# Batch 0's Q, K and V projections moved into the idle slots of the scan layer's last step, with the attention layer starting from stored results

A Trainium2 kernel in Tile, reviewed for correctness before it was run.

## The reference

~~~python
import numpy as np
import jax
import jax.numpy as jnp
def _softmax(x, axis=-1):
    return jax.nn.softmax(x, axis=axis)
def _gelu(x):
    return jax.nn.gelu(x, approximate=True)
def _silu(x):
    return jax.nn.silu(x)
def _sigmoid(x):
    return jax.nn.sigmoid(x)
def _layernorm(x, axis=-1, eps=1e-05):
    m = jnp.mean(x, axis=axis, keepdims=True)
    v = jnp.var(x, axis=axis, keepdims=True)
    return (x - m) / jnp.sqrt(v + eps)
def _scatter_add(tgt, idx, src, axis=0):
    return tgt.at[idx].add(src)
def _segment_sum(src, seg, n):
    return jax.ops.segment_sum(src, seg, n)
kernel_name = 'mk_seq_postln_d1_jaxref_r4_8a79c0'
def setup_inputs(seed: int=0):
    np.random.seed(seed)
    _w = jnp.asarray
    def _L0_attn_setup():
        import jax, jax.numpy as jnp
        import numpy as np
        from functools import partial
        B_, L_, H_, DIN_, K_, N_, R_ = (2, 512, 256, 512, 4, 16, 64)
        def _selective_scan(x, delta, A, Bm, Cm, D):
            dA = jnp.exp(jnp.einsum('bld,dn->bldn', delta, A))
            dBx = jnp.einsum('bld,bln->bldn', delta * x, Bm)
            b, l, d, n = dA.shape
            def step(z, inp):
                dA_t, dBx_t, c_t = inp
                z = dA_t * z + dBx_t
                y = jnp.einsum('bdn,bn->bd', z, c_t)
                return (z, y)
            z0 = jnp.zeros((b, d, n), x.dtype)
            _, ys = jax.lax.scan(step, z0, (jnp.moveaxis(dA, 1, 0), jnp.moveaxis(dBx, 1, 0), jnp.moveaxis(Cm, 1, 0)))
            y = jnp.moveaxis(ys, 0, 1)
            return y + x * D
        key = jax.random.key(seed)
        ks = jax.random.split(key, 9)
        s = lambda f: 1.0 / f ** 0.5
        A = jnp.tile(jnp.arange(1, N_ + 1, dtype=jnp.float32)[None, :], (DIN_, 1))
        return {'hidden_states': jax.random.normal(ks[0], (B_, L_, H_), jnp.float32), 'w_in': jax.random.normal(ks[1], (2 * DIN_, H_), jnp.float32) * s(H_), 'w_conv': jax.random.normal(ks[2], (DIN_, 1, K_), jnp.float32) * s(DIN_), 'w_xproj': jax.random.normal(ks[3], (R_ + 2 * N_, DIN_), jnp.float32) * s(DIN_), 'w_dt': jax.random.normal(ks[4], (DIN_, R_), jnp.float32) * s(R_), 'b_dt': jnp.zeros((DIN_,), jnp.float32), 'A_log': jnp.log(A), 'D': jnp.ones((DIN_,), jnp.float32), 'w_out': jax.random.normal(ks[5], (H_, DIN_), jnp.float32) * s(DIN_)}
    _L0_attn_in = _L0_attn_setup()
    def _L0_ffn_setup():
        import jax, jax.numpy as jnp
        import numpy as np
        NUM_HEADS = 16
        TOP_K = 2
        key = jax.random.key(seed)
        ks = jax.random.split(key, 5)
        B, S, D, E = (4, 512, 256, 8)
        scale = 0.02
        return {'x': jax.random.normal(ks[0], (B, S, D), dtype=jnp.float32), 'W_qkv': jax.random.normal(ks[1], (D, 3 * D), dtype=jnp.float32) * scale, 'b_qkv': jnp.zeros((3 * D,), dtype=jnp.float32), 'W_gate': jax.random.normal(ks[2], (D, E), dtype=jnp.float32) * scale, 'b_gate': jnp.zeros((E,), dtype=jnp.float32), 'W_experts': jax.random.normal(ks[3], (E, D, D), dtype=jnp.float32) * scale, 'b_experts': jnp.zeros((E, D), dtype=jnp.float32)}
    _L0_ffn_in = _L0_ffn_setup()
    _d = {'L0_attn_hidden_states': _L0_attn_in['hidden_states'], 'L0_attn_w_in': _L0_attn_in['w_in'], 'L0_attn_w_conv': _L0_attn_in['w_conv'], 'L0_attn_w_xproj': _L0_attn_in['w_xproj'], 'L0_attn_w_dt': _L0_attn_in['w_dt'], 'L0_attn_b_dt': _L0_attn_in['b_dt'], 'L0_attn_A_log': _L0_attn_in['A_log'], 'L0_attn_D': _L0_attn_in['D'], 'L0_attn_w_out': _L0_attn_in['w_out'], 'L0_ffn_W_qkv': _L0_ffn_in['W_qkv'], 'L0_ffn_b_qkv': _L0_ffn_in['b_qkv'], 'L0_ffn_W_gate': _L0_ffn_in['W_gate'], 'L0_ffn_b_gate': _L0_ffn_in['b_gate'], 'L0_ffn_W_experts': _L0_ffn_in['W_experts'], 'L0_ffn_b_experts': _L0_ffn_in['b_experts']}
    _x0 = _d['L0_attn_hidden_states']
    _d['L0_attn_hidden_states'] = jax.random.normal(jax.random.fold_in(jax.random.key(seed), 1), (8, 1024, 256), dtype=_x0.dtype)
    del _x0
    return _d
def reference(L0_attn_hidden_states, L0_attn_w_in, L0_attn_w_conv, L0_attn_w_xproj, L0_attn_w_dt, L0_attn_b_dt, L0_attn_A_log, L0_attn_D, L0_attn_w_out, L0_ffn_W_qkv, L0_ffn_b_qkv, L0_ffn_W_gate, L0_ffn_b_gate, L0_ffn_W_experts, L0_ffn_b_experts):
    def _L0_attn_ref(hidden_states, w_in, w_conv, w_xproj, w_dt, b_dt, A_log, D, w_out):
        import jax, jax.numpy as jnp
        import numpy as np
        from functools import partial
        B_, L_, H_, DIN_, K_, N_, R_ = (2, 512, 256, 512, 4, 16, 64)
        def _selective_scan(x, delta, A, Bm, Cm, D):
            dA = jnp.exp(jnp.einsum('bld,dn->bldn', delta, A))
            dBx = jnp.einsum('bld,bln->bldn', delta * x, Bm)
            b, l, d, n = dA.shape
            def step(z, inp):
                dA_t, dBx_t, c_t = inp
                z = dA_t * z + dBx_t
                y = jnp.einsum('bdn,bn->bd', z, c_t)
                return (z, y)
            z0 = jnp.zeros((b, d, n), x.dtype)
            _, ys = jax.lax.scan(step, z0, (jnp.moveaxis(dA, 1, 0), jnp.moveaxis(dBx, 1, 0), jnp.moveaxis(Cm, 1, 0)))
            y = jnp.moveaxis(ys, 0, 1)
            return y + x * D
        b, l, h = hidden_states.shape
        d_in, n = A_log.shape
        hs_res = hidden_states @ w_in.T
        hs, res = (hs_res[..., :d_in], hs_res[..., d_in:])
        xc = jnp.moveaxis(hs, 1, 2)
        xc = jax.lax.conv_general_dilated(xc, w_conv, window_strides=(1,), padding=[(K_ - 1, 0)], dimension_numbers=('NCH', 'OIH', 'NCH'), feature_group_count=d_in)
        hs = jax.nn.silu(jnp.moveaxis(xc, 1, 2))
        A = -jnp.exp(A_log)
        x_dbl = hs @ w_xproj.T
        dt, Bm, Cm = (x_dbl[..., :R_], x_dbl[..., R_:R_ + n], x_dbl[..., R_ + n:])
        delta = jax.nn.softplus(dt @ w_dt.T + b_dt)
        y = _selective_scan(hs, delta, A, Bm, Cm, D)
        y = y * jax.nn.silu(res)
        return y @ w_out.T
    def _L0_ffn_ref(x, W_qkv, b_qkv, W_gate, b_gate, W_experts, b_experts):
        import jax, jax.numpy as jnp
        import numpy as np
        NUM_HEADS = 16
        TOP_K = 2
        B, S, D = x.shape
        H = NUM_HEADS
        hd = D // H
        E = W_gate.shape[-1]
        qkv = (x @ W_qkv + b_qkv).reshape(B, S, 3, H, hd)
        q, k, v = (qkv[:, :, 0], qkv[:, :, 1], qkv[:, :, 2])
        attn = jnp.einsum('bqhd,bkhd->bhqk', q, k) / jnp.sqrt(jnp.asarray(hd, x.dtype))
        attn = jax.nn.softmax(attn, axis=-1)
        attn_out = jnp.einsum('bhqk,bkhd->bqhd', attn, v).reshape(B, S, D)
        gate = jax.nn.softmax(x @ W_gate + b_gate, axis=-1)
        top_g, top_i = jax.lax.top_k(gate, TOP_K)
        combine = jnp.sum(jax.nn.one_hot(top_i, E, dtype=x.dtype) * top_g[..., None], axis=2)
        expert_out = jnp.einsum('bsd,edf->bsef', x, W_experts) + b_experts
        moe_out = jnp.einsum('bsef,bse->bsf', expert_out, combine)
        return attn_out + moe_out
    x = L0_attn_hidden_states
    x = _layernorm(x + _L0_attn_ref(x, L0_attn_w_in, L0_attn_w_conv, L0_attn_w_xproj, L0_attn_w_dt, L0_attn_b_dt, L0_attn_A_log, L0_attn_D, L0_attn_w_out), axis=-1)
    x = _layernorm(x + _L0_ffn_ref(x, L0_ffn_W_qkv, L0_ffn_b_qkv, L0_ffn_W_gate, L0_ffn_b_gate, L0_ffn_W_experts, L0_ffn_b_experts), axis=-1)
    return x
_drawn_inputs = setup_inputs
def setup_inputs(seed=0):
    import zlib
    import numpy as np
    out = dict(_drawn_inputs(seed))
    spreads = {'L0_attn_b_dt': (0.0, 2.0),
     'L0_attn_D': (1.0, 0.6),
     'L0_ffn_b_qkv': (0.0, 0.1),
     'L0_ffn_b_gate': (0.0, 0.1),
     'L0_ffn_b_experts': (0.0, 0.329)}
    factors = {'L0_attn_w_xproj': 8.0,
     'L0_attn_w_dt': 8.0,
     'L0_attn_A_log': 28.819,
     'L0_ffn_W_qkv': 5.679}
    for name, (base, spread) in spreads.items():
        noise = np.random.default_rng([zlib.crc32(name.encode()), seed]).standard_normal(out[name].shape)
        drawn = base * np.exp(spread * noise) if base else spread * noise
        out[name] = jnp.asarray(drawn.astype(out[name].dtype))
    for name, factor in factors.items():
        out[name] = (out[name] * factor).astype(out[name].dtype)
    return out
~~~

## The kernel before

This version passed the check below.

~~~python
from contextlib import ExitStack
import concourse.bass as bass
import concourse.tile as tile
from concourse import mybir
from concourse._compat import with_exitstack
from concourse.masks import make_identity
F32 = mybir.dt.float32
F32R = mybir.dt.float32r
AF = mybir.ActivationFunctionType
ALU = mybir.AluOpType
AX = mybir.AxisListType
PSUM = bass.MemoryType.PSUM
DRAM = bass.MemoryType.DRAM
P = 128
H = 256
DIN = 512
NS = 16
R = 64
KC = 4
CH = DIN // P
HK = H // P
LT = 512
NH = 16
HD = 16
NE = 8
EPS = 1e-5
def step(gen):
    if gen is not None:
        next(gen, None)
def drain(gen):
    if gen is not None:
        for _ in gen:
            pass
SLOTS = """
ph1 e12 ph2 e13 ph3 e14 e15 po0
po1 po2 po3 - - pc0 pc1 -
- - - yt0 yt1 pr0 pr1 pg
- - - - - pc2 pc3 -
- px0 px1 - e0 pd0 pd1 gt
- e1 bi0 e2 bi1 pd2 pd3 e3
- e4 e5 e6 - pr2 pr3 e7
- e8 e9 pt0 pt1 e10 e11 ph0
""".split()
@with_exitstack
def scan_moe_layer(
    ctx, tc, ident, x, w_in, w_conv, w_x, w_dt, b_dt, a_log, d_skip, w_out, sel, rep,
    w_gate, b_gate, w_exp, b_exp, acc, x2T,
):
    nc = tc.nc
    NB, L, _ = x.shape
    NSTEP = L // LT
    TT = LT // P
    NM, NR, ND = 4, 4, 32
    ORDER = (0, 2, 1, 3)
    wp = ctx.enter_context(tc.tile_pool(name="s_w", bufs=1))
    p1 = ctx.enter_context(tc.tile_pool(name="s_1", bufs=1))
    p2 = ctx.enter_context(tc.tile_pool(name="s_2", bufs=2))
    p5 = ctx.enter_context(tc.tile_pool(name="s_5", bufs=5))
    p6 = ctx.enter_context(tc.tile_pool(name="s_6", bufs=6))
    ps_y = ctx.enter_context(tc.tile_pool(name="s_psy", bufs=1, space=PSUM))
    ps_a = ctx.enter_context(tc.tile_pool(name="s_psa", bufs=3, space=PSUM))
    ps_b = ctx.enter_context(tc.tile_pool(name="s_psb", bufs=1, space=PSUM))
    ps_m = ctx.enter_context(tc.tile_pool(name="s_psm", bufs=3, space=PSUM))
    dp = ctx.enter_context(tc.tile_pool(name="s_dram", bufs=2, space=DRAM))
    steps = [(b, s) for b in range(NB) for s in range(NSTEP)]
    NSTEPS, QUADS = len(steps), CH * 4
    K = NSTEPS * QUADS
    work = [{} for _ in steps]
    quads = {}
    def load_x(i, tag):
        b, s = steps[i]
        pool = p1 if tag == "xp" else p2
        t = work[i][tag] = pool.tile([P, TT, H], F32, tag=tag, name=f"{tag}_{b}_{s}")
        nc.sync.dma_start(t, x[b, s * LT : (s + 1) * LT, :].rearrange("(t p) h -> p t h", p=P))
    load_x(0, "xp")
    wi = wp.tile([P, HK, 2 * DIN], F32, name="wi")
    nc.sync.dma_start(wi, w_in.rearrange("(k p) d -> p k d", p=P))
    wc = wp.tile([P, CH, NR], F32, name="wc")
    nc.sync.dma_start(wc, w_conv)
    sl = wp.tile([P, ND], F32, name="sl")
    nc.sync.dma_start(sl, sel)
    wx = wp.tile([P, CH, R + 48], F32, name="wx")
    nc.vector.memset(wx, 0.0)
    wxr = w_x.rearrange("(c p) r -> p c r", p=P)
    nc.sync.dma_start(wx[:, :, 0 : R + NS], wxr[:, :, 0 : R + NS])
    nc.sync.dma_start(wx[:, :, R + 32 : R + 48], wxr[:, :, R + NS : R + 2 * NS])
    wd = wp.tile([R, DIN], F32, name="wd")
    nc.sync.dma_start(wd, w_dt)
    bd = wp.tile([P, CH], F32, name="bd")
    nc.sync.dma_start(bd, b_dt)
    dd = wp.tile([P, CH], F32, name="dd")
    nc.sync.dma_start(dd, d_skip)
    am = wp.tile([P, CH, 4, NR], F32, name="am")
    nc.sync.dma_start(am.rearrange("p c g r -> p (c g r)"), a_log)
    wo = wp.tile([P, CH, H], F32, name="wo")
    nc.sync.dma_start(wo, w_out.rearrange("(c p) h -> p c h", p=P))
    rp = wp.tile([R + NS, 2, P], F32, name="rp")
    nc.sync.dma_start(rp[R : R + NS].rearrange("n g p -> n (g p)"), rep)
    cw = wp.tile([P, CH, NR, ND], F32, name="cw")
    for c in range(CH):
        for r in range(NR):
            nc.vector.tensor_scalar_mul(cw[:, c, r, :], sl, wc[:, c, r : r + 1])
    amf = am.rearrange("p c g r -> p (c g r)")
    nc.scalar.activation(amf, amf, AF.Exp)
    nc.vector.tensor_scalar_mul(amf, amf, -1.0)
    dg = wp.tile([P, CH, P], F32, name="dg")
    for c in range(CH):
        nc.vector.tensor_scalar_mul(dg[:, c, :], ident, dd[:, c : c + 1])
    half = wp.tile([P, TT], F32, name="half")
    nc.gpsimd.memset(half, -0.5)
    zero = wp.tile([P, KC - 1], F32, name="zero")
    nc.gpsimd.memset(zero, 0.0)
    wg = wp.tile([P, HK, NE], F32, name="wg")
    nc.sync.dma_start(wg, w_gate.rearrange("(k p) e -> p k e", p=P))
    bg = wp.tile([1, NE], F32, name="bg")
    nc.sync.dma_start(bg, b_gate.unsqueeze(0))
    one = wp.tile([1, P], F32, name="one")
    nc.gpsimd.memset(one, 1.0)
    be = wp.tile([NE, H], F32, name="be")
    nc.sync.dma_start(be, b_exp)
    we = wp.tile([P, HK, NE, H], F32, name="we")
    lower = wp.tile([P, NE, NE], F32, name="lower")
    nc.gpsimd.memset(lower, 1.0)
    nc.gpsimd.affine_select(
        out=lower, in_=lower, compare_op=ALU.is_gt, fill=0.0, base=0,
        pattern=[[1, NE], [-1, NE]], channel_multiplier=0,
    )
    state = wp.tile([P, CH, 4, NR], F32, name="state")
    def bank(name):
        return ps_m.tile([P, LT], F32, tag="mm", name=name)
    def transposed(name, xt, k):
        pt = bank(name)
        for t in range(TT):
            nc.tensor.transpose(pt[:, t * P : (t + 1) * P], xt[:, t, k * P : (k + 1) * P], ident)
        return pt
    def unit_pt(i, k):
        o = work[i]
        pt = transposed(f"pt_{i}_{k}", o["xp"], k)
        if k == 0:
            o["xT"] = p1.tile([P, HK, LT], F32, tag="xT", name=f"xT_{i}")
        yield 2, lambda: nc.scalar.copy(o["xT"][:, k, :], pt)
    def project(name, i, col):
        pr = bank(name)
        for k in range(HK):
            nc.tensor.matmul(pr, wi[:, k, col : col + P], work[i]["xT"][:, k, :], start=(k == 0), stop=(k == HK - 1))
        return pr
    def load_taps(i, c):
        b, s = steps[i]
        t = work[i]["hx", c] = p2.tile([P, NR, LT], F32, tag="hx", name=f"hx_{i}_{c}")
        src = work[i]["hd", c].rearrange("(r d) t -> d r t", d=ND)
        for k in range(KC):
            nc.sync.dma_start(t[ND * k : ND * k + ND], src[:, :, s * LT + k : s * LT + k + LT])
    def unit_ph(i, c):
        b, s = steps[i]
        o = work[i]
        ph = project(f"ph_{i}_{c}", i, c * P)
        hd = work[i - 1]["hd", c] if s else dp.tile([P, KC - 1 + L], F32, tag=f"hd{c}", name=f"hd_{b}_{c}")
        o["hd", c] = hd
        def read():
            hs = p2.tile([P, LT], F32, tag="hs", name=f"hs_{i}_{c}")
            nc.scalar.copy(hs, ph)
            if s == 0:
                nc.sync.dma_start(hd[:, 0 : KC - 1], zero)
            nc.sync.dma_start(hd[:, KC - 1 + s * LT : KC - 1 + (s + 1) * LT], hs)
            if c < 2:
                load_taps(i, c)
        yield 2, read
    def unit_pc(i, c):
        o = work[i]
        pc = o["pc", c] = bank(f"pc_{i}_{c}")
        hx = o.pop(("hx", c))
        for r in range(NR):
            nc.tensor.matmul(pc[ND * r : ND * r + ND, :], cw[:, c, r, :], hx[:, r, :], start=True, stop=True)
        if c < 2:
            load_taps(i, c + 2)
        def read():
            for d in (c - 1, c):
                o["u", d] = p6.tile([P, LT], F32, tag="u", name=f"u_{i}_{d}")
                nc.scalar.activation(o["u", d], o.pop(("pc", d)), AF.Silu)
        if c % 2:
            yield 2, read
    def unit_px(i, j):
        o = work[i]
        if j == 0:
            o["px"] = bank(f"px_{i}")
        px = o["px"]
        for c in (2 * j, 2 * j + 1):
            nc.tensor.matmul(px[: R + 48, :], wx[:, c, :], o["u", c], start=(c == 0), stop=(c == CH - 1))
        def read():
            xd = o["xd"] = p2.tile([R + 48, LT], F32, tag="xd", name=f"xd_{i}")
            nc.scalar.copy(xd, px[: R + 48, :])
            bc = o["bc"] = dp.tile([2, NS, LT], F32, tag="bc", name=f"bc_{i}")
            for a in range(2):
                nc.sync.dma_start(bc[a], xd[R + 32 * a : R + 32 * a + NS, :])
        if j:
            yield 2, read
    def unit_pd(i, c):
        o = work[i]
        pd = o["pd", c] = bank(f"pd_{i}_{c}")
        nc.tensor.matmul(pd, wd[:, c * P : (c + 1) * P], o["xd"][0:R, :], start=True, stop=True)
        def read():
            for d in (c - 1, c):
                du = p2.tile([P, 2, LT], F32, tag="du", name=f"du_{i}_{d}")
                nc.scalar.activation(du[:, 0, :], o.pop(("pd", d)), AF.Softplus, bias=bd[:, d : d + 1])
                nc.gpsimd.tensor_mul(du[:, 1, :], du[:, 0, :], o["u", d])
                dl = o["dl", d] = dp.tile([P, 2, LT], F32, tag=f"dl{d}", name=f"dl_{i}_{d}")
                nc.sync.dma_start(dl, du)
        if c % 2:
            yield 2, read
    def unit_pr(i, c):
        o = work[i]
        o["pr", c] = project(f"pr_{i}_{c}", i, DIN + c * P)
        if c == 0:
            o["g"] = p2.tile([P, CH, LT], F32, tag="g", name=f"g_{i}")
        def read():
            for d in (c - 1, c):
                nc.scalar.activation(o["g"][:, d, :], o.pop(("pr", d)), AF.Silu)
        if c % 2:
            yield 2, read
    def unit_po(i, t):
        o = work[i]
        xt = o["xf"]
        if t == 0:
            for key, shape in (("mv", [P, TT, 2]), ("rs", [P, TT]), ("nm", [P, TT])):
                o[key] = p1.tile(shape, F32, tag=f"ln_{key}", name=f"{key}_s{i}")
        mv, rs, nm = o["mv"], o["rs"], o["nm"]
        po = bank(f"po_{i}_{t}")
        for c in range(CH):
            nc.tensor.matmul(
                po[:, 0:H], o["g"][:, c, t * P : (t + 1) * P], wo[:, c, :], start=(c == 0), stop=(c == CH - 1)
            )
        def read():
            nc.vector.tensor_add(xt[:, t, :], po[:, 0:H], xt[:, t, :])
            st = p2.tile([P, 6], F32, tag="ln_st", name=f"st_s{i}_{t}")
            nc.vector.bn_stats(st, xt[:, t, :])
            nc.vector.bn_aggr(mv[:, t, :], st)
        def scale():
            nc.gpsimd.tensor_scalar_add(rs, mv[:, :, 1], EPS)
            nc.gpsimd.tensor_tensor(rs, rs, half, ALU.pow)
            nc.gpsimd.tensor_mul(nm, mv[:, :, 0], rs)
            nc.gpsimd.tensor_scalar_mul(nm, nm, -1.0)
        def apply():
            for j in (t - 1, t):
                nc.scalar.activation(xt[:, j, :], xt[:, j, :], AF.Identity, bias=nm[:, j : j + 1], scale=rs[:, j : j + 1])
        yield 2, read
        if t == TT - 1:
            yield 2, scale
        if t % 2:
            yield 9 - t // 2, apply
    def unit_yt(i, k):
        b, s = steps[i]
        o = work[i]
        pt = transposed(f"yt_{i}_{k}", o["xf"], k)
        if k == 0:
            o["yT"] = p1.tile([P, HK, LT], F32, tag="yT", name=f"yT_{i}")
        def read():
            nc.scalar.copy(o["yT"][:, k, :], pt)
            if k == HK - 1:
                nc.sync.dma_start(x2T[b][:, :, s * LT : (s + 1) * LT], o["yT"])
        yield 2, read
    def unit_pg(i, _):
        o = work[i]
        pg = bank(f"pg_{i}")[:, 0 : TT * NE].rearrange("p (t e) -> p t e", e=NE)
        for t in range(TT):
            for k in range(HK):
                nc.tensor.matmul(
                    pg[:, t, :], o["yT"][:, k, t * P : (t + 1) * P], wg[:, k, :], start=(k == 0), stop=False
                )
            nc.tensor.matmul(pg[:, t, :], one, bg, start=False, stop=True)
        full = [P, TT, NE, NE]
        lg = p1.tile([P, TT, NE], F32, tag="lg", name=f"lg_{i}")
        mx = p1.tile([P, TT], F32, tag="gmx", name=f"gmx_{i}")
        ex = p1.tile([P, TT, NE], F32, tag="gex", name=f"gex_{i}")
        sm = p1.tile([P, TT, 1], F32, tag="gsm", name=f"gsm_{i}")
        pairs = p1.tile([P, 2] + full[1:], F32, tag="gp", name=f"gp_{i}")
        gt, eq = pairs[:, 0], pairs[:, 1]
        rk = p1.tile([P, TT, NE], F32, tag="grk", name=f"grk_{i}")
        cb = o["cb"] = p1.tile([P, TT, NE], F32, tag="gcb", name=f"gcb_{i}")
        def logits():
            nc.scalar.copy(lg, pg)
            nc.vector.tensor_reduce(mx, pg, AX.X, ALU.max, negate=True)
        def compare():
            for t in range(TT):
                nc.scalar.activation(ex[:, t, :], pg[:, t, :], AF.Exp, bias=mx[:, t : t + 1], accum_out=sm[:, t, :])
            other = lg.unsqueeze(2).to_broadcast(full)
            own = pg.unsqueeze(3).to_broadcast(full)
            nc.vector.tensor_tensor(gt, other, own, ALU.is_gt)
            nc.vector.tensor_tensor(eq, other, own, ALU.is_equal)
        def ties():
            nc.vector.reciprocal(sm, sm)
            nc.gpsimd.tensor_mul(eq, eq, lower.unsqueeze(1).to_broadcast(full))
            nc.gpsimd.tensor_add(gt, gt, eq)
        def rank():
            nc.vector.tensor_reduce(rk, gt, AX.X, ALU.add)
        def chosen():
            nc.gpsimd.tensor_scalar(rk, rk, 1.5, None, ALU.is_lt)
            nc.gpsimd.tensor_mul(ex, ex, sm.to_broadcast([P, TT, NE]))
            nc.gpsimd.tensor_mul(cb, rk, ex)
        yield 2, logits
        yield 3, compare
        yield 4, ties
        yield 8, rank
        yield 9, chosen
    def unit_gt(i, _):
        o = work[i]
        pc = bank(f"pgt_{i}")
        for t in range(TT):
            nc.tensor.matmul(pc[:NE, t * P : (t + 1) * P], o["cb"][:, t, :], ident, start=True, stop=True)
        def read():
            o["cT"] = p1.tile([NE, LT], F32, tag="gp", name=f"gcT_{i}")
            nc.scalar.copy(o["cT"], pc[:NE, :])
        yield 2, read
    def unit_bi(i, t2):
        o = work[i]
        pe = bank(f"pbi_{i}_{t2}").rearrange("p (e f) -> p e f", e=2)
        for j in range(2):
            t = 2 * t2 + j
            nc.tensor.matmul(pe[:, j, :], o["cT"][:, t * P : (t + 1) * P], be, start=True, stop=True)
        xt = o["xf"][:, 2 * t2 : 2 * t2 + 2, :]
        yield 2, lambda: nc.vector.tensor_add(xt, pe, xt)
    def unit_e(i, n):
        b, s = steps[i]
        o = work[i]
        t, e2 = divmod(n, NE // 2)
        xt = o["xf"]
        pe = bank(f"pe_{i}_{n}")
        for k in range(HK):
            nc.tensor.matmul(
                pe, o["yT"][:, k, t * P : (t + 1) * P],
                we[:, k, 2 * e2 : 2 * e2 + 2, :].rearrange("p e f -> p (e f)"),
                start=(k == 0), stop=(k == HK - 1),
            )
        def read():
            for j in range(2):
                e = 2 * e2 + j
                nc.vector.scalar_tensor_tensor(
                    xt[:, t, :], pe[:, j * H : (j + 1) * H], o["cb"][:, t, e : e + 1], xt[:, t, :], ALU.mult, ALU.add
                )
            if n == 2 * NE - 1:
                nc.sync.dma_start(acc[b][s * LT : (s + 1) * LT, :].rearrange("(t p) h -> p t h", p=P), xt)
        yield 2, read
    ahead = {"pt": unit_pt, "ph": unit_ph, "pc": unit_pc, "px": unit_px, "pd": unit_pd, "pr": unit_pr}
    behind = {"po": unit_po, "yt": unit_yt, "pg": unit_pg, "gt": unit_gt, "bi": unit_bi, "e": unit_e}
    due = {}
    def slot(t):
        i, j = divmod(t, len(SLOTS))
        if j == 8 and 0 < i + 2 < NSTEPS:
            load_x(i + 2, "xp")
        if j == 2 and 0 < i <= NSTEPS:
            load_x(i - 1, "xf")
        for read in due.pop(t, ()):
            read()
        name = SLOTS[j].rstrip("0123456789")
        n = int(SLOTS[j][len(name) :] or 0)
        reads = ()
        if name in ahead:
            m = i + 2 if name in ("pt", "ph") and j >= 56 else i + 1
            if 0 <= m < NSTEPS:
                reads = ahead[name](m, n)
        elif name in behind:
            m = i - 2 if name == "e" and j < 16 else i - 1
            if 0 <= m < NSTEPS:
                reads = behind[name](m, n)
        for later, read in reads:
            due.setdefault(t + later, []).append(read)
    def place(k):
        i, cj = divmod(k, QUADS)
        c, j = divmod(cj, 4)
        return i, c, ORDER[j], work[i]
    def copy_b(k):
        i, c, g, o = place(k)
        pb = quads["b", k] = ps_b.tile([P, LT], F32, tag="pb", name=f"pb_{k}")
        nc.tensor.matmul(pb, rp[R : R + NS, g, :], o["xd"][R : R + NS, :], start=True, stop=True)
    def load_bc(i, g):
        o = work[i]
        for a, tag in ((0, "bt"), (1, "ct")):
            if a == 1 or g > 1:
                t = o[tag, g] = p1.tile([P, LT], F32, tag=f"{tag}{g}", name=f"{tag}_{i}_{g}")
                for m in range(NM):
                    row = o["bc"][a, 4 * m + g : 4 * m + g + 1]
                    nc.sync.dma_start(t[ND * m : ND * m + ND], row.to_broadcast([ND, LT]))
    def load_chunk(i, c):
        t = work[i]["ex", c] = p2.tile([P, NR, 2, LT], F32, tag="ex", name=f"ex_{i}_{c}")
        src = work[i].pop(("dl", c)).rearrange("(r d) a t -> d r (a t)", d=ND)
        for m in range(NM):
            nc.sync.dma_start(t[ND * m : ND * m + ND].rearrange("d r a t -> d r (a t)"), src)
    def exp(n):
        k, r = divmod(n, NR)
        if k >= K:
            return
        i, c, g, o = place(k)
        da = quads[k, r] = ps_a.tile([P, LT], F32, tag="da", name=f"da_{n}")
        nc.scalar.activation(da, o["ex", c][:, r, 0, :], AF.Exp, scale=am[:, c, g, r : r + 1])
    def times_b(k):
        if k >= K:
            return
        i, c, g, o = place(k)
        t = quads[k] = p5.tile([P, NR, LT], F32, tag="dz", name=f"dz_{k}")
        full = [P, NR, LT]
        if g < 2:
            nc.vector.tensor_mul(t, o["ex", c][:, :, 1, :], quads.pop(("b", k)).unsqueeze(1).to_broadcast(full))
        else:
            nc.gpsimd.tensor_mul(t, o["ex", c][:, :, 1, :], o["bt", g].unsqueeze(1).to_broadcast(full))
    def times_c(k):
        i, c, g, o = place(k)
        t = quads[k]
        nc.gpsimd.tensor_mul(t, t, o["ct", g].unsqueeze(1).to_broadcast([P, NR, LT]))
    def sum_states(k):
        i, c, g, o = place(k)
        if g == ORDER[0]:
            y = o["y"] = ps_y.tile([P, LT], F32, tag="y", name=f"y_{i}_{c}")
            nc.tensor.matmul(y, dg[:, c, :], o.pop(("u", c)), start=True, stop=True)
        y, t = o["y"], quads.pop(k)
        for r in range(NR):
            nc.tensor.matmul(
                y[ND * r : ND * r + ND, :], sl, t[:, r, :], start=False, stop=True, skip_group_check=True
            )
    def gate(k):
        i, c, g, o = place(k)
        if g == ORDER[-1]:
            nc.vector.tensor_mul(o["g"][:, c, :], o["y"], o["g"][:, c, :])
    eng = mybir.EngineType
    with tc.manual_schedule(engines={eng.PE, eng.Activation, eng.DVE, eng.Pool}):
        for t in range(-len(SLOTS) - 8, 0):
            slot(t)
        load_chunk(0, 0)
        for g in ORDER:
            load_bc(0, g)
        load_chunk(0, 1)
        for k in range(HK):
            nc.sync.dma_start(we[:, k], w_exp[:, k * P : (k + 1) * P, :].rearrange("e p f -> p e f"))
        copy_b(0)
        times_b(0)
        copy_b(2)
        times_b(1)
        exp(0)
        exp(1)
        for k in range(K + 2):
            i, cj = divmod(k, QUADS)
            if cj > 12 and i + 1 < NSTEPS:
                load_bc(i + 1, ORDER[cj - 13])
            if cj == 0 and 0 < i < NSTEPS:
                load_bc(i, ORDER[3])
            for r in range(NR):
                if k < K:
                    _, c, g, _ = place(k)
                    da, t = quads.pop((k, r)), quads[k]
                    nc.vector.tensor_tensor_scan(
                        t[:, r, :], da, t[:, r, :],
                        0.0 if steps[i][1] == 0 else state[:, c, g, r : r + 1], ALU.mult, ALU.add,
                    )
                    exp(NR * k + r + 2)
                if r == 0 and 0 <= k - 2 < K:
                    sum_states(k - 2)
                if r == 1:
                    times_b(k + 2)
                    if cj % 4 == 3 and k // 4 + 2 < CH * NSTEPS:
                        load_chunk(*divmod(k // 4 + 2, CH))
                if r == 2 and 0 <= k - 2 < K:
                    gate(k - 2)
                if r == 3:
                    if k % 2 == 0 and k + 4 < K:
                        copy_b(k + 4)
                    if k < K:
                        if steps[i][1] + 1 < NSTEP:
                            nc.scalar.copy(state[:, c, g, :], quads[k][:, :, LT - 1])
                        times_c(k)
                slot(NR * k + r)
        for t in range(NR * (K + 2), len(SLOTS) * (NSTEPS + 1) + 18):
            slot(t)
@with_exitstack
def attention_layer(ctx, tc, ident, acc_in, x2T, w_qkv, b_qk, b_v, out):
    nc = tc.nc
    NB = len(acc_in)
    S = acc_in[0].shape[0]
    NT = S // P
    QB = 512
    NQ = S // QB
    TQ = QB // P
    NP = NH // 2
    HC = P // HD
    KS = 4 * HD
    RING = 3
    LEAD = 24
    TILES = 2 * NT
    PIECES = 24
    VW = HD + 1
    wp = ctx.enter_context(tc.tile_pool(name="a_w", bufs=1))
    p1 = ctx.enter_context(tc.tile_pool(name="a_1", bufs=1))
    p2 = ctx.enter_context(tc.tile_pool(name="a_2", bufs=2))
    p3 = ctx.enter_context(tc.tile_pool(name="a_3", bufs=3))
    p5 = ctx.enter_context(tc.tile_pool(name="a_5", bufs=5))
    ps_s = ctx.enter_context(tc.tile_pool(name="a_pss", bufs=3, space=PSUM))
    ps_a = ctx.enter_context(tc.tile_pool(name="a_psa", bufs=1, space=PSUM))
    ps_m = ctx.enter_context(tc.tile_pool(name="a_psm", bufs=1, space=PSUM))
    dp = ctx.enter_context(tc.tile_pool(name="a_dram", bufs=2, space=DRAM))
    wr = wp.tile([P, HK, 3 * H], F32, name="wr")
    nc.sync.dma_start(wr, w_qkv.rearrange("(k p) f -> p k f", p=P))
    bqk = wp.tile([P, 2, H // P], F32, name="bqk")
    nc.sync.dma_start(bqk, b_qk)
    bv = wp.tile([P, H], F32, name="bv")
    nc.sync.dma_start(bv, b_v.partition_broadcast(P))
    half = wp.tile([P, NT], F32, name="ahalf")
    nc.gpsimd.memset(half, -0.5)
    vaug = []
    for i in range(2):
        t = wp.tile([P, NT, NH * VW + 32 - VW], F32, name=f"vaug{i}")
        nc.gpsimd.memset(t, 1.0)
        vaug.append(t)
    qmx, kmx, qst, kst = [], [], [], []
    for i in range(RING):
        qmx.append(wp.tile([P, S], F32R, name=f"qmx{i}"))
        kmx.append(wp.tile([P, S], F32R, name=f"kmx{i}"))
        qst.append(wp.tile([KS + 2, 2, S], F32R, name=f"qst{i}"))
        t = wp.tile([KS + 2, 2, S], F32R, name=f"kst{i}")
        nc.gpsimd.memset(t[KS : KS + 2].bitcast(F32), 1.0)
        kst.append(t)
    def prep(b, o):
        acc = p2.tile([P, NT, H], F32, tag="acc", name=f"acc_{b}")
        nc.sync.dma_start(acc, acc_in[b].rearrange("(t p) h -> p t h", p=P))
        o["acc"] = acc
        xT = p2.tile([P, HK, S], F32, tag="xT", name=f"axT_{b}")
        nc.sync.dma_start(xT, x2T[b])
        yield
        yield
        o["d"] = []
        for c in range(H // P):
            d = dp.tile([2, P, 2, 2, S], F32, tag=f"qk{c}", name=f"qk_{b}_{c}")
            o["d"].append(d)
            for a in range(2):
                for q in range(NQ):
                    pq = ps_m.tile([P, QB], F32, tag="mm", name=f"pq_{b}_{c}_{a}_{q}")
                    for k in range(HK):
                        nc.tensor.matmul(
                            pq, wr[:, k, a * H + c * P : a * H + (c + 1) * P], xT[:, k, q * QB : (q + 1) * QB],
                            start=(k == 0), stop=(k == HK - 1),
                        )
                    hl = p3.tile([P, 2, QB], F32R, tag="hl", name=f"hl_{b}_{c}_{a}_{q}")
                    nc.scalar.activation(hl[:, 0, :], pq, AF.Identity, bias=bqk[:, a, c : c + 1])
                    nc.vector.scalar_tensor_tensor(
                        hl[:, 1, :], pq, bqk[:, a, c : c + 1], hl[:, 0, :].bitcast(F32), ALU.add, ALU.subtract
                    )
                    for i in range(2):
                        dst = d[a, :, :, i, :] if a == 0 else d[a, :, i, :, :]
                        nc.sync.dma_start(dst[:, :, q * QB : (q + 1) * QB], hl.bitcast(F32))
                    yield
        va = vaug[b % 2]
        o["v"] = va
        for t2 in range(NT // 2):
            pv = ps_m.tile([P, 2, H], F32, tag="mm", name=f"pv_{b}_{t2}")
            for j in range(2):
                t = 2 * t2 + j
                for k in range(HK):
                    nc.tensor.matmul(
                        pv[:, j, :], xT[:, k, t * P : (t + 1) * P], wr[:, k, 2 * H :],
                        start=(k == 0), stop=(k == HK - 1),
                    )
            for j in range(2):
                nc.vector.tensor_add(
                    va[:, 2 * t2 + j, 0 : NH * VW].rearrange("p (h d) -> p h d", d=VW)[:, :, 0:HD],
                    pv[:, j, :].rearrange("p (h d) -> p h d", d=HD), bv.rearrange("p (h d) -> p h d", d=HD),
                )
            yield
    pairs = [(b, p) for b in range(NB) for p in range(NP)]
    work = [{} for _ in range(NB)]
    def rows_of(i, a):
        b, p = pairs[i]
        c, r = divmod(2 * p, HC)
        return work[b]["d"][c][a, HD * r : HD * r + 2 * HD].rearrange("d i j s -> (d i j) s")
    def load_max(i):
        if i < len(pairs):
            for a, t in ((0, qmx[i % RING]), (1, kmx[i % RING])):
                nc.sync.dma_start(t.bitcast(F32), rows_of(i, a))
    def load_pair(i):
        if i < len(pairs):
            for a, t in ((0, qst[i % RING]), (1, kst[i % RING])):
                for hh in range(2):
                    nc.sync.dma_start(t[0:KS, hh, :].bitcast(F32), rows_of(i, a)[KS * hh : KS * hh + KS])
    def maxima():
        def insert(i, mn):
            pt = ps_m.tile([P, P], F32, tag="mm", name=f"pm_{i}")
            nc.tensor.transpose(pt[:TILES, :], mn, ident)
            mr = p2.tile([TILES, 2, P], F32R, tag="mr", name=f"mr_{i}")
            nc.scalar.copy(mr[:, 0, :], pt[:TILES, :])
            nc.vector.tensor_sub(mr[:, 1, :], pt[:TILES, :], mr[:, 0, :].bitcast(F32))
            for hh in range(2):
                for l in range(2):
                    nc.sync.dma_start(
                        qst[i % RING][KS + l : KS + l + 1, hh, :].bitcast(F32),
                        mr[hh * NT : (hh + 1) * NT, l, :].bitcast(F32),
                    )
        mn = None
        for i, (b, p) in enumerate(pairs):
            qt_, kt_ = qmx[i % RING], kmx[i % RING]
            mh = p2.tile([P, 2, NT, NQ], F32, tag="mh", name=f"mh_{b}_{p}")
            for t in range(NT):
                for kh in range(NQ):
                    s = ps_s.tile([P, 2, QB], F32, tag="s", name=f"sm_{b}_{p}_{t}_{kh}")
                    for hh in range(2):
                        rows = slice(KS * hh, KS * hh + KS)
                        nc.tensor.matmul(
                            s[:, hh, :], qt_[rows, t * P : (t + 1) * P], kt_[rows, kh * QB : (kh + 1) * QB],
                            start=True, stop=True,
                        )
                    nc.vector.tensor_reduce(mh[:, :, t, kh], s, AX.X, ALU.max)
                    if i and t == 1 and kh == 0:
                        insert(i - 1, mn)
                    yield
            mn = p2.tile([P, TILES], F32, tag="mn", name=f"mn_{b}_{p}")
            nc.vector.tensor_reduce(mn.rearrange("p (h t) -> p h t", h=2), mh, AX.X, ALU.max, negate=True)
            load_max(i + RING)
        yield
        insert(i, mn)
        yield
    live = {}
    def score(n):
        i, m = divmod(n, TILES)
        kt, hh = divmod(m, 2)
        qt_, kt_ = qst[i % RING], kst[i % RING]
        s = ps_s.tile([P, S], F32, tag="s", name=f"sc_{i}_{kt}_{hh}")
        for q in range(NQ):
            cols = slice(q * QB, (q + 1) * QB)
            nc.tensor.matmul(s[:, cols], kt_[:, hh, kt * P : (kt + 1) * P], qt_[:, hh, cols], start=True, stop=True)
        e = live[n] = p5.tile([P, S], F32, tag="es", name=f"es_{i}_{kt}_{hh}")
        nc.scalar.activation(e, s, AF.Exp, scale=HD**-0.5)
        if m == TILES - 1:
            load_pair(i + RING)
    def weigh(n):
        i, m = divmod(n, TILES)
        kt = m // 2
        b, p = pairs[i]
        va = work[b]["v"]
        if kt == 0:
            live["av"] = ps_a.tile([P, QB], F32, tag="av", name=f"av_{i}")
        av = live["av"]
        es = [live.pop(n), live.pop(n + 1)]
        for q in range(NQ):
            for hh in range(2):
                j, h = 2 * q + hh, 2 * p + hh
                nc.tensor.matmul(
                    av[32 * j : 32 * j + 32, :], va[:, kt, VW * h : VW * h + 32],
                    es[hh][:, q * QB : (q + 1) * QB], start=(kt == 0), stop=(kt == NT - 1),
                )
        if kt == NT - 1:
            avs = live["avs"] = p2.tile([P, QB], F32, tag="avs", name=f"avs_{i}")
            nc.scalar.copy(avs, av)
    def collect(i):
        b, p = pairs[i]
        avs, acc = live.pop("avs"), work[b]["acc"]
        pt = ps_m.tile([P, TQ, NQ, 2, 32], F32, tag="mm", name=f"pa_{i}")
        for t in range(TQ):
            nc.tensor.transpose(
                pt[:, t].rearrange("p q h s -> p (q h s)"), avs[:, t * P : (t + 1) * P], ident
            )
        rc = p2.tile([P, TQ, NQ, 2, 1], F32, tag="rc", name=f"rc_{i}")
        nc.vector.reciprocal(rc, pt[:, :, :, :, HD : HD + 1])
        ot = p2.tile([P, NQ, TQ, 2, HD], F32, tag="ot", name=f"ot_{i}")
        for q in range(NQ):
            nc.vector.tensor_mul(
                ot[:, q], pt[:, :, q, :, 0:HD], rc[:, :, q].to_broadcast([P, TQ, 2, HD])
            )
        dst = acc[:, :, 2 * HD * p : 2 * HD * (p + 1)]
        nc.gpsimd.tensor_add(dst, dst, ot.rearrange("p q t h d -> p (q t) (h d)"))
    def normalize(b):
        acc = work[b]["acc"]
        mv = p2.tile([P, NT, 2], F32, tag="ln_mv", name=f"mv_a{b}")
        for t in range(NT):
            st = p2.tile([P, 6], F32, tag="ln_st", name=f"st_a{b}_{t}")
            nc.vector.bn_stats(st, acc[:, t, :])
            nc.vector.bn_aggr(mv[:, t, :], st)
            if t % 2:
                yield
        ve = p2.tile([P, NT], F32, tag="ln_ve", name=f"ve_a{b}")
        nc.vector.tensor_scalar_add(ve, mv[:, :, 1], EPS)
        rs = p2.tile([P, NT], F32, tag="ln_rs", name=f"rs_a{b}")
        nc.gpsimd.tensor_tensor(rs, ve, half, ALU.pow)
        yield
        yield
        for t in range(NT):
            nc.vector.tensor_scalar(
                acc[:, t, :], acc[:, t, :], mv[:, t, 0:1], rs[:, t : t + 1], ALU.subtract, ALU.mult
            )
            if t % 2:
                yield
        nc.sync.dma_start(out[b].rearrange("(t p) h -> p t h", p=P), acc)
    drain(prep(0, work[0]))
    for i in range(RING):
        load_max(i)
        load_pair(i)
    ALL = TILES * len(pairs)
    PER = TILES * NP
    eng = mybir.EngineType
    with tc.manual_schedule(engines={eng.PE, eng.Activation, eng.DVE, eng.Pool}):
        mx = maxima()
        for _ in range(LEAD):
            step(mx)
        gens, due = [], 0.0
        for n in range(ALL + 7):
            b, m = divmod(n, PER)
            if m == 8 and b + 1 < NB:
                gens.append(prep(b + 1, work[b + 1]))
            if m == PER - LEAD - 2:
                while gens:
                    drain(gens.pop(0))
            due += PIECES / (PER - LEAD - 12)
            step(mx)
            if n % 2 == 0 and 0 <= n - 4 < ALL:
                weigh(n - 4)
            if n < ALL:
                score(n)
            done = (n - 6) // TILES - 1
            if (n - 6) % TILES == 0 and 0 <= done < len(pairs):
                collect(done)
                if done % NP == NP - 1:
                    gens.insert(0, normalize(done // NP))
            elif gens and due >= 1.0:
                due = min(due - 1.0, 1.0)
                if next(gens[0], gens) is gens:
                    gens.pop(0)
        while gens:
            drain(gens.pop(0))
@with_exitstack
def tile_kernel(
    ctx: ExitStack, tc, x, w_in, w_conv, w_x, w_dt, b_dt, a_log, d_skip, w_out, sel, rep,
    w_qkv, b_qk, b_v, w_gate, b_gate, w_exp, b_exp, out,
):
    nc = tc.nc
    cpool = ctx.enter_context(tc.tile_pool(name="const", bufs=1))
    dpool = ctx.enter_context(tc.tile_pool(name="x2", bufs=1, space=DRAM))
    ident = cpool.tile([P, P], F32, name="ident")
    make_identity(nc, ident)
    NB, L, _ = x.shape
    acc = [dpool.tile([L, H], F32, tag=f"acc_{b}", name=f"acc_d{b}") for b in range(NB)]
    x2T = [dpool.tile([P, HK, L], F32, tag=f"x2T_{b}", name=f"x2T_d{b}") for b in range(NB)]
    scan_moe_layer(
        tc, ident, x, w_in, w_conv, w_x, w_dt, b_dt, a_log, d_skip, w_out, sel, rep,
        w_gate, b_gate, w_exp, b_exp, acc, x2T,
    )
    attention_layer(tc, ident, acc, x2T, w_qkv, b_qk, b_v, out)
def kernel(**inputs):
    import numpy as np
    import concourse.bacc as bacc
    from concourse.bass_utils import run_bass_kernel_spmd
    i = {k.removeprefix("L0_attn_").removeprefix("L0_ffn_"): np.asarray(v) for k, v in inputs.items()}
    b_qkv = i["b_qkv"]
    laid = {
        "x": i["hidden_states"],
        "w_in": i["w_in"].T,
        "w_conv": i["w_conv"].reshape(CH, 4, 32, KC).transpose(3, 2, 0, 1).reshape(P, CH, 4),
        "w_x": i["w_xproj"].T,
        "w_dt": i["w_dt"].T,
        "b_dt": i["b_dt"].reshape(CH, P).T,
        "a_log": i["A_log"].reshape(CH, 4, 32, 4, 4).transpose(3, 2, 0, 4, 1).reshape(P, CH * 16),
        "d_skip": i["D"].reshape(CH, P).T,
        "w_out": i["w_out"].T,
        "sel": np.tile(np.eye(32, dtype=np.float32), (4, 1)),
        "rep": np.repeat(np.eye(NS, dtype=np.float32).reshape(NS, 4, 4)[:, :, :2].transpose(0, 2, 1), 32, axis=2).reshape(NS, 2 * P),
        "w_qkv": i["W_qkv"],
        "b_qk": b_qkv[: 2 * H].reshape(2, H // P, P).transpose(2, 0, 1),
        "b_v": b_qkv[2 * H :],
        "w_gate": i["W_gate"],
        "b_gate": i["b_gate"],
        "w_exp": i["W_experts"],
        "b_exp": i["b_experts"],
    }
    nc = bacc.Bacc("TRN2", target_bir_lowering=False, num_devices=1)
    arrays, args = {}, []
    for name, a in laid.items():
        a = np.ascontiguousarray(a)
        arrays[f"in_{name}"] = a
        args.append(nc.dram_tensor(f"in_{name}", a.shape, mybir.dt.from_np(a.dtype), kind="ExternalInput").ap())
    out = nc.dram_tensor("out_0", laid["x"].shape, F32, kind="ExternalOutput").ap()
    with tile.TileContext(nc) as tc:
        tile_kernel(tc, *args, out)
    r = run_bass_kernel_spmd(nc, [arrays], core_ids=[0])
    return r.results[0]["out_0"]
~~~

## The change

In the last scan step there is no next step to prepare, so the slots of the "ahead" units stand empty. The change fills them with batch 0's Q/K projections (split into high and low parts) and V projections. These write the DRAM tiles `qk0` and `v0`, and the SBUF space they need comes from existing tags that are idle at that point. The attention layer then loads batch 0's results instead of computing them, and begins `prep(1)` during the lead-in of the maxima.

~~~diff
--- before.py
+++ after.py
@@ -21,8 +21,9 @@
 HK = H // P
 LT = 512
 NH = 16
 HD = 16
+VW = HD + 1
 NE = 8
 EPS = 1e-5
 def step(gen):
     if gen is not None:
@@ -43,9 +44,9 @@
 """.split()
 @with_exitstack
 def scan_moe_layer(
     ctx, tc, ident, x, w_in, w_conv, w_x, w_dt, b_dt, a_log, d_skip, w_out, sel, rep,
-    w_gate, b_gate, w_exp, b_exp, acc, x2T,
+    w_gate, b_gate, w_exp, b_exp, acc, x2T, w_qkv, b_qk, qk0, v0,
 ):
     nc = tc.nc
     NB, L, _ = x.shape
     NSTEP = L // LT
@@ -338,8 +339,60 @@
                 )
             if n == 2 * NE - 1:
                 nc.sync.dma_start(acc[b][s * LT : (s + 1) * LT, :].rearrange("(t p) h -> p t h", p=P), xt)
         yield 2, read
+    last = {}
+    def load_last(h):
+        if h == 0:
+            last["wr"] = p2.tile([P, HK, 3 * H], F32, tag="hx", name="wr0")
+            nc.sync.dma_start(last["wr"], w_qkv.rearrange("(k p) f -> p k f", p=P))
+            last["bqk"] = p1.tile([P, 2, HK], F32, tag="lg", name="bqk0")
+            nc.sync.dma_start(last["bqk"], b_qk)
+            last["va"] = p2.tile([P, TT, VW * NH], F32, tag="hx", name="va0")
+            nc.gpsimd.memset(last["va"], 1.0)
+        last["xT", h] = p1.tile([P, HK, LT], F32, tag=("xT", "xp")[h], name=f"xT0_{h}")
+        nc.sync.dma_start(last["xT", h], x2T[0][:, :, h * LT : (h + 1) * LT])
+    def unit_q(n):
+        h, j = divmod(n, 4)
+        c, a = divmod(j, 2)
+        pq = bank(f"pq0_{n}")
+        for k in range(HK):
+            nc.tensor.matmul(
+                pq, last["wr"][:, k, a * H + c * P : a * H + (c + 1) * P], last["xT", h][:, k, :],
+                start=(k == 0), stop=(k == HK - 1),
+            )
+        def read():
+            hl = p2.tile([P, 2, LT], F32R, tag="du", name=f"hl0_{n}")
+            bias = last["bqk"][:, a, c : c + 1]
+            nc.scalar.activation(hl[:, 0, :], pq, AF.Identity, bias=bias)
+            nc.vector.scalar_tensor_tensor(
+                hl[:, 1, :], pq, bias, hl[:, 0, :].bitcast(F32), ALU.add, ALU.subtract
+            )
+            for i in range(2):
+                dst = qk0[c][a, :, :, i, :] if a == 0 else qk0[c][a, :, i, :, :]
+                nc.sync.dma_start(dst[:, :, h * LT : (h + 1) * LT], hl.bitcast(F32))
+        yield 2, read
+    def unit_v(n):
+        h, t2 = divmod(n, 2)
+        pv = bank(f"pv0_{n}").rearrange("p (t f) -> p t f", t=2)
+        for j in range(2):
+            t = 2 * t2 + j
+            for k in range(HK):
+                nc.tensor.matmul(
+                    pv[:, j, :], last["xT", h][:, k, t * P : (t + 1) * P], last["wr"][:, k, 2 * H :],
+                    start=(k == 0), stop=(k == HK - 1),
+                )
+        def read():
+            va = last["va"]
+            for j in range(2):
+                nc.scalar.copy(
+                    va[:, 2 * t2 + j, :].rearrange("p (h d) -> p h d", d=VW)[:, :, 0:HD],
+                    pv[:, j, :].rearrange("p (h d) -> p h d", d=HD),
+                )
+            if t2 == 1:
+                nc.sync.dma_start(v0[:, h * TT : (h + 1) * TT, :], va)
+        yield 2, read
+    LAST = {13: "v0", 14: "v1", 20: "q0", 21: "q1", 22: "q2", 24: "q3", 29: "v2", 31: "v3", 33: "q4", 35: "q5", 38: "q6", 43: "q7"}
     ahead = {"pt": unit_pt, "ph": unit_ph, "pc": unit_pc, "px": unit_px, "pd": unit_pd, "pr": unit_pr}
     behind = {"po": unit_po, "yt": unit_yt, "pg": unit_pg, "gt": unit_gt, "bi": unit_bi, "e": unit_e}
     due = {}
     def slot(t):
@@ -352,8 +405,15 @@
             read()
         name = SLOTS[j].rstrip("0123456789")
         n = int(SLOTS[j][len(name) :] or 0)
         reads = ()
+        if i == NSTEPS - 1:
+            if j in (2, 4):
+                load_last(j // 2 - 1)
+            if name in ahead or name == "-":
+                key = LAST.get(j, "")
+                reads = unit_q(int(key[1:])) if key[:1] == "q" else unit_v(int(key[1:])) if key else ()
+                name = ""
         if name in ahead:
             m = i + 2 if name in ("pt", "ph") and j >= 56 else i + 1
             if 0 <= m < NSTEPS:
                 reads = ahead[name](m, n)
@@ -468,9 +528,9 @@
                 slot(NR * k + r)
         for t in range(NR * (K + 2), len(SLOTS) * (NSTEPS + 1) + 18):
             slot(t)
 @with_exitstack
-def attention_layer(ctx, tc, ident, acc_in, x2T, w_qkv, b_qk, b_v, out):
+def attention_layer(ctx, tc, ident, acc_in, x2T, w_qkv, b_qk, b_v, qk0, v0, out):
     nc = tc.nc
     NB = len(acc_in)
     S = acc_in[0].shape[0]
     NT = S // P
@@ -483,9 +543,8 @@
     RING = 3
     LEAD = 24
     TILES = 2 * NT
     PIECES = 24
-    VW = HD + 1
     wp = ctx.enter_context(tc.tile_pool(name="a_w", bufs=1))
     p1 = ctx.enter_context(tc.tile_pool(name="a_1", bufs=1))
     p2 = ctx.enter_context(tc.tile_pool(name="a_2", bufs=2))
     p3 = ctx.enter_context(tc.tile_pool(name="a_3", bufs=3))
@@ -518,8 +577,16 @@
     def prep(b, o):
         acc = p2.tile([P, NT, H], F32, tag="acc", name=f"acc_{b}")
         nc.sync.dma_start(acc, acc_in[b].rearrange("(t p) h -> p t h", p=P))
         o["acc"] = acc
+        va = o["v"] = vaug[b % 2]
+        if b == 0:
+            o["d"] = qk0
+            nc.sync.dma_start(va[:, :, 0 : NH * VW], v0)
+            for t in range(NT):
+                vh = va[:, t, 0 : NH * VW].rearrange("p (h d) -> p h d", d=VW)[:, :, 0:HD]
+                nc.gpsimd.tensor_add(vh, vh, bv.rearrange("p (h d) -> p h d", d=HD))
+            return
         xT = p2.tile([P, HK, S], F32, tag="xT", name=f"axT_{b}")
         nc.sync.dma_start(xT, x2T[b])
         yield
         yield
@@ -543,10 +610,8 @@
                     for i in range(2):
                         dst = d[a, :, :, i, :] if a == 0 else d[a, :, i, :, :]
                         nc.sync.dma_start(dst[:, :, q * QB : (q + 1) * QB], hl.bitcast(F32))
                     yield
-        va = vaug[b % 2]
-        o["v"] = va
         for t2 in range(NT // 2):
             pv = ps_m.tile([P, 2, H], F32, tag="mm", name=f"pv_{b}_{t2}")
             for j in range(2):
                 t = 2 * t2 + j
@@ -691,14 +756,16 @@
     PER = TILES * NP
     eng = mybir.EngineType
     with tc.manual_schedule(engines={eng.PE, eng.Activation, eng.DVE, eng.Pool}):
         mx = maxima()
-        for _ in range(LEAD):
+        gens, due = [prep(1, work[1])], 0.0
+        for n in range(LEAD):
             step(mx)
-        gens, due = [], 0.0
+            if n % 2 == 0:
+                step(gens[0])
         for n in range(ALL + 7):
             b, m = divmod(n, PER)
-            if m == 8 and b + 1 < NB:
+            if m == 8 and 0 < b < NB - 1:
                 gens.append(prep(b + 1, work[b + 1]))
             if m == PER - LEAD - 2:
                 while gens:
                     drain(gens.pop(0))
@@ -731,13 +798,15 @@
     make_identity(nc, ident)
     NB, L, _ = x.shape
     acc = [dpool.tile([L, H], F32, tag=f"acc_{b}", name=f"acc_d{b}") for b in range(NB)]
     x2T = [dpool.tile([P, HK, L], F32, tag=f"x2T_{b}", name=f"x2T_d{b}") for b in range(NB)]
+    qk0 = [dpool.tile([2, P, 2, 2, L], F32, tag=f"qk0_{c}", name=f"qk0_{c}") for c in range(H // P)]
+    v0 = dpool.tile([P, L // P, NH * (HD + 1)], F32, name="v0")
     scan_moe_layer(
         tc, ident, x, w_in, w_conv, w_x, w_dt, b_dt, a_log, d_skip, w_out, sel, rep,
-        w_gate, b_gate, w_exp, b_exp, acc, x2T,
+        w_gate, b_gate, w_exp, b_exp, acc, x2T, w_qkv, b_qk, qk0, v0,
     )
-    attention_layer(tc, ident, acc, x2T, w_qkv, b_qk, b_v, out)
+    attention_layer(tc, ident, acc, x2T, w_qkv, b_qk, b_v, qk0, v0, out)
 def kernel(**inputs):
     import numpy as np
     import concourse.bacc as bacc
     from concourse.bass_utils import run_bass_kernel_spmd
~~~

## The check

The check is the build for the chip, then a run in the instruction-level simulator with its race detector on. The run must end, and the outputs must be finite and agree with the reference within bounds. The ways it can end:

A. it passes
B. a data race: two accesses to the same memory (SBUF, PSUM or DRAM) that nothing orders, a PSUM bank conflict among them
C. a semaphore race: a wait that different increments can meet, or an increment or clear that is not ordered with a wait and can change what the wait sees
D. deadlock or hang: instructions wait on each other for ever, whether the build finds the cycle, the simulator stops, or the run times out
E. NaN or inf turns up in an output or on the way
F. wrong values: finite, but they differ from the reference by more than the check allows
G. a read of memory that was never written or still holds another tile's data, or an access out of bounds
H. the build refuses the kernel: no space, an operand or instruction that the hardware rules do not allow, or a check of the builder such as low-precision accumulation
I. the chip stops the program with an error

## The review, before the run

NSTEPS is 16 and there are 64 slots per step. At `i == 15` the ahead units would serve step 16, so they are free. The behind units still run in full for step 14.

**Borrowed slots, tag by tag**
- `hx` (2 bufs): its last reader is `pc3` of step 15, at i=14 slot 30. `wr0` needs 1536 and `va0` 1088 of 2048 floats. Safe.
- `xT`: last read by `pr3` at i=14 slot 54. `xp`: last read by `pt1` at i=13 slot 60. Both are free at i=15, slots 2 and 4. Safe.
- `du` (2 bufs): last used by `pd` at i=14. `hl0` has the same size. Safe.
- `lg` (`p1`, one buffer): not idle. `load_last(0)` writes `bqk0` into it at i=15 slot 2. `unit_pg(14)` runs at slot 23 and creates `lg_14` under the same tag. Its first write is `nc.scalar.copy(lg, pg)` in `logits`, at slot 25.

**The `lg` cycle**
- The readers of `bqk0` are the reads of the q units, two slots after issue: q1 at 23, q2 at 24, q3 at 26, q4 at 35, q5 at 37 and q6 at 40.
- `lg_14` can take the only slot once every access to `bqk0` is done, the slot-40 one included.
- Those accesses include `nc.scalar.activation(hl[:, 0, :], pq, AF.Identity, bias=bias)` on ScalarE, in the code after the slot-25 copy.
- `tc.manual_schedule` names Activation, so its instructions should keep code order. The Trainium skill's page "PSUM — Partial Sum Buffer" adds that the ScalarE queue is strict FIFO.
- The copy therefore waits for q3's activation, which stands behind the copy. DVE reads `bqk0` too, but ScalarE alone closes the cycle. The build should find it.

**A second fault, masked by the first**
- `LAST` is consulted only under `if name in ahead or name == "-"`.
- Slot 20 is `yt1` and slot 43 is `e2`, both behind units. `q0` and `q7` are never issued.
- Then `qk0[0][0, ..., 0:512]` (Q) and `qk0[1][1, ..., 512:1024]` (K) have no writer. `load_max` and `load_pair` for batch 0 would read never-written DRAM, so they would read NaN.
- This needs a run. A deadlock at build comes first.

**Checked and found safe**
- The V units at 13, 14, 29 and 31 are in ahead or empty slots and all run. `va0` is rewritten for h=1 after the first store to `v0`, and Tile tracks that hazard.
- The ones column of `va0` comes from the memset and is never overwritten. `prep(0)` reloads all 272 columns and adds `bv` only to the 16 data columns of each head.
- PSUM: the new units use `bank()`, with no new banks beyond 1+3+1+3 = 8. The two V groups in one bank run one after the other, each with its own start and stop.
- `x2T[0]` was written many steps earlier and is a tracked DRAM tile.
- `prep(0)` is still a generator and `drain` works on it. `prep(1)` starts in the lead-in, and the guard `0 < b < NB - 1` avoids a second `prep(1)`. `vaug[1]`, `acc` and `xT` have two buffers.
- The hi/lo split and biases repeat the old `prep` arithmetic, so numerics are unchanged.

The place that deserves the least trust is `p1.tile([P, 2, HK], F32, tag="lg", name="bqk0")`, which lives from slot 2 to slot 40 across `lg_14`. The `LAST` table comes next. Without the `lg` cycle, the missing q units would surface instead.

A 1%, B 1%, C 1%, D 79%, E 9%, F 1%, G 6%, H 2%, I 0%

Forecast: D

## The result

The version deadlocked.

~~~text
DeadlockException: Deadlock detected!
Tile lg_14_11374 (needed by I-11403, InstTensorCopy from kernel.py::281) is waiting for a slot of tag 'lg' of pool 's_1' (bufs=1); all of that tag's slots are held by bqk0_11134.
Tile ex_15_3_11440 (needed by I-11441, InstDMACopy from kernel.py::446) is waiting for a slot of tag 'ex' of pool 's_2' (bufs=2); all of that tag's slots are held by ex_15_1_11079, ex_15_2_11264.
Tile pv0_3_11460 (needed by I-11461, InstMatmult from kernel.py::380) is waiting for a slot of tag 'mm' of pool 's_psm' (bufs=3); all of that tag's slots are held by pg_14_11361, pq0_3_11395, pv0_2_11445.
If the tiles on a line above must be live at the same time, raise bufs= for their tag or give some of them another tag.
  line 842, in kernel: with tile.TileContext(nc) as tc:
~~~

## The repair

A later version passed the same check. Against the failing version:

~~~diff
--- before.py
+++ after.py
@@ -345,7 +345,7 @@
         if h == 0:
             last["wr"] = p2.tile([P, HK, 3 * H], F32, tag="hx", name="wr0")
             nc.sync.dma_start(last["wr"], w_qkv.rearrange("(k p) f -> p k f", p=P))
-            last["bqk"] = p1.tile([P, 2, HK], F32, tag="lg", name="bqk0")
+            last["bqk"] = wp.tile([P, 2, HK], F32, name="bqk0")
             nc.sync.dma_start(last["bqk"], b_qk)
             last["va"] = p2.tile([P, TT, VW * NH], F32, tag="hx", name="va0")
             nc.gpsimd.memset(last["va"], 1.0)
@@ -391,7 +391,7 @@
             if t2 == 1:
                 nc.sync.dma_start(v0[:, h * TT : (h + 1) * TT, :], va)
         yield 2, read
-    LAST = {13: "v0", 14: "v1", 20: "q0", 21: "q1", 22: "q2", 24: "q3", 29: "v2", 31: "v3", 33: "q4", 35: "q5", 38: "q6", 43: "q7"}
+    LAST = {13: "v0", 15: "v1", 17: "q0", 21: "q1", 24: "q2", 25: "q3", 28: "v2", 30: "v3", 33: "q4", 35: "q5", 38: "q6", 45: "q7"}
     ahead = {"pt": unit_pt, "ph": unit_ph, "pc": unit_pc, "px": unit_px, "pd": unit_pd, "pr": unit_pr}
     behind = {"po": unit_po, "yt": unit_yt, "pg": unit_pg, "gt": unit_gt, "bi": unit_bi, "e": unit_e}
     due = {}
~~~

## Which parts matter

Each of these was run through the same check:

- only the part of the repair at lines 348 to 348 (from `last["bqk"] = p1.tile([P, 2, HK], F32, tag="lg", name="bqk0")`) of the failing version: produced NaN or inf ("NonfiniteError: qk0_0_81 has 65536 nan elements, 50%")
- only the part of the repair at lines 394 to 394 (from `LAST = {13: "v0", 14: "v1", 20: "q0", 21: "q1", 22: "q2", 24: "q3", 29`) of the failing version: deadlocked, as before

## Why

**The fault.** The line `last["bqk"] = p1.tile([P, 2, HK], F32, tag="lg", name="bqk0")` puts a long-lived tile on a tag of pool `s_1`, which has `bufs=1`. `unit_pg` uses the same tag for `lg = p1.tile([P, TT, NE], F32, tag="lg", name=f"lg_{i}")`, and that unit still runs in the last step.

**Code order at `i == 15`.**
- Slot 2: `load_last(0)` loads `bqk0` and takes the slot.
- Slot 21 issues q1 and slot 22 issues q2. Their reads of the bias come at slots 23 and 24.
- Slot 23 issues `pg` with `m = i - 1 = 14`. Its `logits` part, `nc.scalar.copy(lg, pg)`, comes at slot 25. This is the waiter: it is the first write of `lg_14`.
- Slot 24 issues q3, whose bias read comes at slot 26. The reads of q4, q5 and q6 come at 35, 37 and 40.

So the waiter stands in the middle of the holder's uses. `lg_14` needs the slot that `bqk0` keeps until the read at slot 40. The reads from slot 26 on include `nc.scalar.activation(hl[:, 0, :], pq, AF.Identity, bias=bias)` on ScalarE. ScalarE is listed in `tc.manual_schedule`, so they stand behind the copy. Each side waits for the other. The tool's first line says this: `lg_14_11374` waits for tag `lg`, held by `bqk0_11134`.

**The other two lines of the message follow from it.**
- `ex_15_3` is loaded at quad 7 of the step, `r == 1`. Before that, in code, come the last four exponentials of chunk 1. They are issued from quad 6, `r == 2` onwards, which is after the slot-25 copy on ScalarE. Hence `ex_15_1` is not released.
- `pv0_3` is issued at slot 31 and needs a bank. `pg_14` is read by the blocked copy. `pq0_3` and `pv0_2` are read by ScalarE work behind it.

**A second fault.** `LAST` is consulted only under `if name in ahead or name == "-"`. Slots 20 (`yt1`) and 43 (`e2`) hold behind units, so `q0` and `q7` were never issued.

**What the runs decide.**
- Line 348 alone moves the tile to `wp` with its own tag. The deadlock is gone and the run stops with "qk0_0_81 has 65536 nan elements, 50%". One read by `load_max` covers 32 × 2 × 2 rows of 1024, or 131072 elements. The missing `q0` is Q of chunk 0, columns 0 to 511, which is exactly half of that.
- Line 394 alone still deadlocks. In the new table, bias reads at slots 26, 27 and later still follow the copy at 25.

Both parts are needed, and both are cures. The first removes the shared slot. The second puts `q0` at 17 and `q7` at 45, an empty slot and an ahead slot, so both units are issued.

**Not settled.** The table also moves `v1`, `q2`, `q3`, `v2` and `v3`. Their old slots were already eligible, so issuing them did not require it. Whether changing only `q0` and `q7`, together with line 348, would pass is not run. The lack of a writer for `q7`'s region is read from the code; the NaN run stopped at `qk0_0` first. The message does not list the pending readers of `bqk0`; those come from counting slots.

## On a chip

The build refuses the kernel, so nothing reaches a chip. If the same waits were emitted, ScalarE would hang, because the Trainium skill's page "PSUM — Partial Sum Buffer" calls its queue strict FIFO and the copy would wait on work behind it. The skipped `q0` and `q7` would do harm on a chip too: by the code, batch 0 would read parts of `qk0` that this kernel never wrote, though what those bytes would hold is not shown.

## The review in hindsight

The review named the cause and the right letter. The deciding step was to ask of each borrowed tag whether its old user still runs at `i == 15`. For `lg` it found `unit_pg(14)` at slot 23 with its copy at slot 25. It then listed the bias reads on both sides: "q1 at 23, q2 at 24, q3 at 26, q4 at 35, q5 at 37 and q6 at 40". That order, together with ScalarE keeping code order, gives the cycle.

It also found the second fault by comparing `LAST` with `SLOTS`, predicted NaN from it, and said the deadlock would come first. The run with only line 348 repaired confirmed this for `q0`.

No real flaw shows. It did not trace the knock-on waits for `ex` and `mm`, which were not needed for the forecast.

## What to carry to other kernels

When a new tile borrows an existing tag, list every remaining first write under that tag and compare it with the last use of the borrower. With one buffer, a first write that falls between two uses of the borrower on the same engine, when that engine is held to code order, is a deadlock. When work is keyed by slot number, check every key against the condition that looks it up, because a key that never matches drops the work silently. Run each repair separately where possible: here the deadlock hid the unwritten data behind it.
